# A change to a kernel

A Trainium2 kernel in raw Bass. Each change is traced through the code before it is run; then its result is given, and at the end why.

## The inputs

From the reference program:

~~~python
kernel_name = 'mk_xattn_ffn_d1_seqx_r4_3e3110'
~~~

The reference program's inputs, by name, type and shape:

~~~text
x: float32 [1, 2048, 256]
ctx_1024: float32 [1, 1601, 256]
L0_xattn_Wq: float32 [256, 256]
L0_xattn_bq: float32 [256]
L0_xattn_Wk: float32 [256, 256]
L0_xattn_bk: float32 [256]
L0_xattn_Wv: float32 [256, 256]
L0_xattn_bv: float32 [256]
L0_xattn_Wo: float32 [256, 256]
L0_xattn_bo: float32 [256]
L0_ffn_W_in: float32 [256, 1024]
L0_ffn_b_in: float32 [1024]
L0_ffn_W_out: float32 [1024, 256]
L0_ffn_b_out: float32 [256]
~~~

## The kernel

This version passes the check below. Parts that the changes do not touch are left out, as marked.

~~~python
import concourse.bass as bass
from concourse import mybir
from contextlib import ExitStack
import numpy as np
T = 2048
TC = 1601
D = 256
FF = 1024
NA, NB = 128, 16
NS, NG, NJ = 64, 16, 4
NM = 32
TOPK = int(2 * np.log(T))
AF = TC // NB
def shape_tables():
# ... lines 15 to 20 left out
    U = np.zeros((NS, NM, NB, 2))
    V = np.zeros((NS, NM, NB, 2))
# ... lines 23 to 44 left out
    UR, UI, W = np.zeros_like(U), np.zeros_like(U), np.zeros_like(V)
# ... lines 46 to 53 left out
    out = {
# ... lines 55 to 58 left out
        "FR": np.concatenate([F.reshape(NA, NG, NJ, 2).transpose(2, 1, 3, 0).reshape(NS, 256), np.zeros((64, 256))], 0),
        "J": np.repeat(np.eye(NJ), NM, axis=0),
        "JT": np.concatenate([np.repeat(np.eye(NJ), NM, axis=0).T, np.zeros((124, 128))], 0),
# ... lines 62 to 67 stand in the diff
    for k, x in out.items():
        at[k] = (pos, pos + x.shape[1])
        pos += x.shape[1]
    return np.concatenate(list(out.values()), 1).astype(np.float32), at, ind.reshape(1, -1).astype(np.float32)
def build(nc, x, ctx_in, wq, wk, wvT, wo, winT, wout, cols, rows, tab, indrow, out, at):
    f32, bf16, f16 = mybir.dt.float32, mybir.dt.bfloat16, mybir.dt.float16
    ALU, ACT, AX = mybir.AluOpType, mybir.ActivationFunctionType, mybir.AxisListType
    MAGIC = 12582912.0
    TAKEN, PAST = -3.3e38, -3.0e38
    NCONST = tab.shape[1]
    es = ExitStack()
    with es:
        SL = 4096
        arena = es.enter_context(nc.sbuf_tensor("arena", [128, 9 * SL], f32))
        def slot(n, cols=SL, skip=0):
            return arena[:, n * SL + skip:n * SL + skip + cols]
        xs = slot(0)
        cx = slot(1)
        xh = slot(2)
        xt = slot(3)
        BU = slot(4, 2048).rearrange("p (g c) -> p g c", g=NG)
        NM_ = slot(4, 2048, 2048).rearrange("p (g c) -> p g c", g=NG)
        indb = slot(4, 2048, 2048)
        ct = slot(5)
        kt = slot(6)
        qt = slot(7)
        wraw = slot(8)
        H = arena[:, 1 * SL:5 * SL].rearrange("p (f t) -> p f t", f=8)
        Hhi = arena[:, 6 * SL:8 * SL].bitcast(f16).rearrange("p (f t) -> p f t", f=8)
        Hlo5 = slot(5).bitcast(f16).rearrange("p (f t) -> p f t", f=4)
        Hlo8 = slot(8).bitcast(f16).rearrange("p (f t) -> p f t", f=4)
        yhi = slot(5, 2048).bitcast(bf16).rearrange("p (h t) -> p h t", h=2)
        ylo = slot(5, 2048, 2048).bitcast(bf16).rearrange("p (h t) -> p h t", h=2)
        def sb(name, shape, dt=f32):
            return es.enter_context(nc.sbuf_tensor(name, shape, dt))
        tabs = sb("tabs", [128, NCONST])
        def tb(name, p=128):
            return tabs[0:p, at[name][0]:at[name][1]]
        def tb3(name):
            return tb(name).rearrange("p (g c) -> p g c", g=NG)
# ... lines 108 to 110 left out
        bvb = sb("bvb", [128, 2, 128])
        winq = sb("winq", [128, 2, FF], bf16)
        woutq = sb("woutq", [128, 8, D], f16)
# ... lines 114 to 140 stand in the diff
        ss1, ss2 = small(8), small(8)
        ym, hm, am, yb, hb = small(4), small(16), small(1), small(1), small(1)
        ysc, hsc, sc1, sc2 = small(1), small(1), small(8), small(1)
        a1, a2, a3 = small(1, 1), small(1, 1), small(1, 1)
        ones = sb("ones", [128, 128])
        identb = sb("identb", [128, 128], bf16)
        ps = es.enter_context(nc.psum_tensor("ps", [128, 8, 512], f32))
        def sem(name):
            return es.enter_context(nc.semaphore(name))
# ... lines 150 to 178 stand in the diff
            "KP": lambda i: [(S["kt_ready"], i + 1)],
            "XD": lambda i: [(S["xt_a" if i % 2 == 0 else "xt_d"], i // 2 + 1)],
# ... lines 181 to 187 left out
            "ME": lambda i: [(S["mean_ready"], 1)],
            "VF": lambda i: [(S["vv_ready"], i + 1)],
# ... lines 190 to 197 stand in the diff
            "IV": lambda i: [(S["x2_ready"], i + 1)],
            "TY": lambda i: [(S["yt_ready"], i + 1)],
            "AM1": lambda i: [(S["a1_ready"], 1)],
            "AM2": lambda i: [(S["ysc_ready"], 1)],
# ... lines 202 to 207 stand in the diff
        def filled(eng, stage, i):
            eng.wait_ge(S["pe"], nth[stage, i] + 1)
        def take_bank(pe, stage, i):
            n = nth[stage, i]
            if n >= 8:
                prev, k = order[n - 8]
                for s, v in emptied[prev](k):
                    pe.wait_ge(s, v)
            return ps[:, n % 8, :]
        block = es.enter_context(nc.Block())
        @block.sync
        def _(sp):
# ... lines 220 to 227 left out
            x3 = x[0].rearrange("(a b) d -> a (b d)", b=NB)
            for i in range(4):
                sp.dma_start(xs[:, 1024 * i:1024 * i + 1024], x3[:, 1024 * i:1024 * i + 1024]).then_inc(ld_xs[i], 16)
            sp.dma_start(indb, indrow[0:1, :].to_broadcast([128, 2048])).then_inc(S["ld_ind"], 16)
            sp.dma_start(wq_s[:], wq.rearrange("(h p) n -> p h n", p=128)).then_inc(S["ld_wq"], 16)
            sp.dma_start(wvT_s[:], wvT.rearrange("(h p) n -> p h n", p=128)).then_inc(S["ld_wv"], 16)
            sp.dma_start(wo_s[:], wo.rearrange("(h p) n -> p h n", p=128)).then_inc(S["ld_wv"], 16)
            sp.dma_start(tabs[:, at["UT"][0]:NCONST], tab[:, at["UT"][0]:NCONST]).then_inc(S["ld_tab"], 16)
            sp.dma_start(rowv[:], rows[0:1, :].to_broadcast([128, 2 * D])).then_inc(S["ld_row"], 16)
            sp.dma_start(wraw[:, 0:2048].rearrange("p (f d) -> p f d", f=8),
                         winT.rearrange("(f p) d -> p f d", p=128)).then_inc(S["ld_win"], 16)
            sp.dma_start(wraw[:, 2048:4096].rearrange("p (f d) -> p f d", f=8),
# ... lines 240 to 260 stand in the diff
        def _(pool):
# ... lines 262 to 268 stand in the diff
            pool.wait_ge(S["ld_tab"], 16)
            g.tensor_copy(identb[:], tb("I")).then_inc(S["identb_ready"], 1)
            pool.wait_ge(S["identb_ready"], 1)
            for j in range(NJ):
                q = slice(32 * j, 32 * j + 32)
                g.tensor_copy(BU[q, :, q], tb3("UT")[q]).then_inc(S["bu_ready"], 1)
# ... lines 275 to 277 left out
            x3 = xs.rearrange("p (b d) -> p b d", b=NB)
            g.tensor_tensor(x3, x3, rowv[:, 0:D].unsqueeze(1).to_broadcast([128, NB, D]), ALU.add).then_inc(S["xb_ready"], 1)
            pool.wait_ge(S["xb_ready"], 1)
# ... lines 281 to 290 stand in the diff
            return v[:, 4 * bq:4 * bq + 4]
        @block.scalar
        def _(act):
            a = nc.scalar
            linked = [0]
            def link(ins_):
                linked[0] += 1
                ins_.then_inc(S["act_link"], 1)
                act.wait_ge(S["act_link"], linked[0])
# ... lines 300 to 311 left out
            for i in range(8):
# ... lines 313 to 320 left out
                else:
                    a.copy(dst, src).then_inc(S["qt_ready"], 1)
            for i in range(4):
                filled(act, "GR", i)
                for j in (0, 1):
                    q = slice(32 * j, 32 * j + 32)
                    ins_ = a.copy(gram[q, 4 * i:4 * i + 4, :],
                                  bank("GR", i).rearrange("p (g c) -> p g c", g=4)[q, :, q])
                ins_.then_inc(S["gram_a"], 1)
            filled(act, "WVO", 0)
            a.copy(wvo[:].rearrange("p h n -> p (h n)"), bank("WVO", 0)).then_inc(S["wvo_ready"], 1)
            filled(act, "BVO", 0)
# ... lines 333 to 366 stand in the diff
                c, f = n // 8, n % 8
# ... lines 368 to 378 stand in the diff
            linked = [0]
            def link(ins_):
                linked[0] += 1
                ins_.then_inc(S["dve_link"], 1)
                dve.wait_ge(S["dve_link"], linked[0])
            x3 = xs.rearrange("p (b d) -> p b d", b=NB)
# ... lines 385 to 400 left out
            def newton(lo, hi):
                r, n_, w = rs[:, lo:hi], nt[:, lo:hi], mv[:, lo:hi, 1]
                link(v.tensor_tensor(n_, r, r, ALU.mult))
                link(v.scalar_tensor_tensor(out=n_, in0=w, scalar=1e-5, in1=n_, op0=ALU.add, op1=ALU.mult))
                link(v.tensor_scalar(n_, n_, -0.5, 1.5, ALU.mult, ALU.add))
                link(v.tensor_tensor(r, r, n_, ALU.mult))
# ... lines 407 to 451 left out
            link(v.tensor_tensor(pr1, bank("UU", 0).rearrange("p (g c) -> p g c", g=NG), tb3("U"), ALU.mult))
# ... lines 453 to 455 left out
            def vproj(i):
                filled(dve, "VP", i)
                for k in range(2):
                    gg = 2 * i + k
                    ins_ = v.scalar_tensor_tensor(out=xh[:, 256 * gg:256 * gg + 256], in0=bvo[:],
                                                  scalar=tb("IND")[:, gg:gg + 1],
                                                  in1=bank("VP", i)[:, 256 * k:256 * k + 256],
# ... lines 463 to 499 stand in the diff
            link(v.tensor_tensor(pr2, tb3("W"), r2.unsqueeze(2).to_broadcast([128, NG, 32]), ALU.mult))
            dve.wait_ge(S["nz_ready"], 1)
            for j in range(NJ):
                q = slice(32 * j, 32 * j + 32)
# ... lines 504 to 539 stand in the diff
            link(v.reduce_max(a2, bank("AM1", 0)[0:1, 0:128], AX.X))
            v.tensor_scalar(a2, a2, 1e-8, None, ALU.max).then_inc(S["a1_ready"], 1)
# ... lines 542 to 546 left out
            v.tensor_scalar(sc1, wx, yb, None, ALU.mult).then_inc(S["ysc_ready"], 1)
            dve.wait_ge(S["yt_ready"], 8)
            yt3 = qt.rearrange("p (h t) -> p h t", h=2)
            def y_round(c):
                v.tensor_scalar(scr[:, c, :].rearrange("p (h t) -> p h t", h=2), yt3[:, :, 512 * c:512 * c + 512],
                                ysc, MAGIC, ALU.mult, ALU.add).then_inc(S["yu_ready"], 1)
            y_round(0)
            for c in range(4):
# ... lines 555 to 564 stand in the diff
                ins_ = v.tensor_reduce(hm[:, n:n + 1], H[:, f:f + 2, 512 * c:512 * c + 512], AX.XY, ALU.max,
                                       apply_absolute_value=True)
            link(ins_)
            v.reduce_max(am, hm, AX.X).then_inc(S["hm_ready"], 1)
# ... lines 569 to 572 left out
            link(v.tensor_copy(hb, bank("HM2", 0)[:, 0:1]))
            link(v.reciprocal(hsc, hb))
# ... lines 575 to 610 stand in the diff
            F = tb("F")
            def done(ins_):
                ins_.then_inc(S["pe"], 1)
# ... lines 614 to 636 left out
            for i in range(8):
# ... lines 638 to 641 left out
                for k in range(4):
                    b = 4 * bq + k
                    last = t.matmul(o[:, 128 * k:128 * k + 128], xh[:, 256 * b + 128 * h:256 * b + 128 * h + 128],
# ... lines 645 to 647 left out
            pe.wait_ge(S["xt_a"], 4)
            pe.wait_ge(S["xt_d"], 4)
            for i in range(8):
                h, c = i // 4, i % 4
                o = take_bank(pe, "QP", i)
# ... lines 653 to 669 stand in the diff
            for h in range(2):
                for k in range(2):
                    last = t.matmul(o[:, 256 * h:256 * h + 256], wvT_s[:, k, 128 * h:128 * h + 128], wo_s[:, k, :],
                                    start=(k == 0), stop=(k == 1))
            done(last)
            pe.wait_ge(S["bvb_ready"], 1)
            o = take_bank(pe, "BVO", 0)
# ... lines 677 to 682 stand in the diff
            o = take_bank(pe, "UU", 0)
            for g in range(NG):
                last = t.matmul(o[:, 32 * g:32 * g + 32], BU[:, g, :], gram[:, g, :], start=True, stop=True)
            done(last)
            def vproj(i):
                o = take_bank(pe, "VP", i)
                for m in range(2):
                    for k in range(2):
                        c0 = 2048 * k + 128 * (2 * i + m)
                        last = t.matmul(o[:, 256 * m:256 * m + 256], ct[:, c0:c0 + 128], wvo[:, k, :],
                                        start=(k == 0), stop=(k == 1))
                done(last)
            pe.wait_ge(S["wvo_ready"], 1)
            vproj(0)
            vproj(1)
# ... lines 698 to 714 stand in the diff
                    g = 2 * i + m
# ... lines 716 to 721 stand in the diff
            pe.wait_ge(S["wg_ready"], 1)
            o = take_bank(pe, "WG2", 0)
            done(t.matmul(o[:, 0:1], ones[0:1, :], a1, start=True, stop=True))
            for h in range(2):
                o = take_bank(pe, "WB", h).bitcast(bf16)
# ... lines 727 to 748 stand in the diff
                    g = 2 * i + m
# ... lines 750 to 762 stand in the diff
                        b = 2 * i + m
                        last = t.transpose(o[:, 256 * h + 128 * m:256 * h + 128 * m + 128],
                                           kt[:, 256 * b + 128 * h:256 * b + 128 * h + 128], tb("I"))
                done(last)
            pe.wait_ge(S["am_ready"], 1)
            o = take_bank(pe, "AM1", 0)
            done(t.transpose(o[0:1, 0:128], am, tb("I")))
            pe.wait_ge(S["a1_ready"], 1)
            o = take_bank(pe, "AM2", 0)
            done(t.matmul(o[:, 0:1], ones[0:1, :], a2, start=True, stop=True))
            pe.wait_ge(S["winq_ready"], 2)
            for n in range(32):
                c, f = n // 8, n % 8
                if f == 0:
                    pe.wait_ge(S["yq_ready"], c + 1)
                o = take_bank(pe, "M1", n)
                first = True
                for k in range(2):
                    for part in (yhi, ylo):
                        last = t.matmul(o, winq[:, k, 128 * f:128 * f + 128], part[:, k, 512 * c:512 * c + 512],
# ... lines 783 to 786 left out
            o = take_bank(pe, "HM1", 0)
            done(t.transpose(o[0:1, 0:128], am, tb("I")))
# ... lines 789 to 805 stand in the diff
    from concourse.bass_utils import run_bass_kernel_spmd
    def cols(v):
# ... lines 808 to 824 left out
~~~

## The check

Each version is built for the chip and then run in the instruction-level simulator with its race detector on. The run must end, and the outputs must be finite and agree with the reference within bounds. A version can fail by a data race, a semaphore race, a deadlock, NaN or inf, wrong values, a read of memory that it has not written, or a refusal by the build. The simulator fills memory that was never written with NaN and refuses most reads of bytes that still belong to an earlier tile. The race detector takes semaphore waits and drains, with what follows from them, as order. Queue order serves between TensorE's matmuls and transposes, except in the row-tile case below; on another engine it does not order a compute instruction's write after an earlier compute instruction's read, whatever the distance. It also counts as data races, when nothing orders them, two engines on one PSUM bank and 32-partition quadrant, reads included; two matmuls from different row tiles of one tiling mode into one bank and quadrant; and two Pool instructions in which different Q7 cores both read or both write the same 16 partitions, the cores being counted from each operand's start partition. A wait on an engine's compute instruction covers its earlier compute instructions. Most reads of SBUF or PSUM bytes last written under another tensor's name are refused, padding included.

## Change 1, to the kernel above

~~~diff
--- before.py
+++ after.py
@@ -62,6 +62,8 @@
         "UR": by_row(UR), "UI": by_row(UI), "V": by_row(V), "W": by_row(W),
         "FT": F.transpose(1, 2, 0).reshape(128, NA),
         "I": np.eye(128),
+        "L": np.triu(np.ones((128, 128)), 1),
+        "DK": np.concatenate([np.kron(np.eye(NB), np.ones((1, NB))), np.zeros((112, 256))], 0),
         "FS": F.reshape(NA, NG, NJ, 2).transpose(0, 3, 2, 1).reshape(NA, 128),
     }
     at, pos = {}, 0
@@ -114,27 +116,33 @@
         colv = sb("colv", [128, 14])
         rowv = sb("rowv", [128, 2 * D])
         scr = sb("scr", [128, 4, 1024])
-        winq_t = scr[:, 2, :].bitcast(bf16).rearrange("p (f d) -> p f d", f=8)
+        scr16 = scr[:].rearrange("p n c -> p (n c)").bitcast(mybir.dt.int16)\
+                      .rearrange("p (n c two) -> p n c two", n=4, two=2)[:, :, :, 0]
+        winq_t = wraw[:, 0:1024].bitcast(bf16).rearrange("p (f d) -> p f d", f=8)
         wtmp = scr[:, 3, 0:D]
         gram = scr[:, 0, 0:512].rearrange("p (g c) -> p g c", g=NG)
         pr1 = scr[:, 0, 512:1024].rearrange("p (g c) -> p g c", g=NG)
         pr2 = scr[:, 1, 0:512].rearrange("p (g c) -> p g c", g=NG)
         in4 = scr[0:NJ, 1, 512:1024]
-        rowA, rowB = slot(6, T + 8)[0:1], slot(7, T + 8)[0:1]
         ins = sb("ins", [NS, NM])
-        sm = sb("sm", [128, 512])
+        sm = sb("sm", [128, 640])
         sq = [0]
         def small(n, p=128):
             sq[0] += n
             return sm[0:p, sq[0] - n:sq[0]]
-        eps, one, negM = small(1), small(1), small(1)
+        eps, one, posM = small(1), small(1), small(1)
         bq128 = small(2)
         st = small(96).rearrange("p (b k) -> p b k", b=NB)
         mv = small(32).rearrange("p (b k) -> p b k", b=NB)
-        sd, rs, nt = small(16), small(16), small(16)
-        ab, mean, sel, ex, wu, wn = (small(16) for _ in range(6))
-        negmx, zr, rz = small(1), small(1), small(1)
-        m8a, m8b = small(8), small(8)
+        sd, rs, nt, nmr = small(16), small(16), small(16), small(16)
+        warm = small(2)
+        ab, mean, ex, wn, eq, pre, gone = (small(16) for _ in range(7))
+        negmx, zr, rz, eqrow, neq = (small(1) for _ in range(5))
+        m16 = small(16, NB)
+        v16, exv, eqv = small(16), small(16), small(16)
+        cand = scr[0:NB, 2, 0:256]
+        left = scr[0:NB, 2, 256:256 + 128]
+        left2 = scr[:, 2, 512:512 + 256]
         r1, r2 = small(16), small(16)
         wx, wm, wom = small(8), small(8), small(8)
         rf, wg, rwg = small(8), small(1), small(1)
@@ -150,29 +158,27 @@
         names = ("ld_F ld_wk ld_ind ld_wq ld_x ld_tab ld_wv ld_win ld_wout ld_col ld_row "
                  "pe dve_link act_link pool_const bu_ready xb_ready x2b_ready nz_ready "
                  "xh_ready kt_ready qt_ready wvo_ready bvo_ready bvb_ready gram_a gram_d ab_ready p2_ready in4_ready "
-                 "ins_in mean_ready row_in row_ready sel_in mx_ready ex_ready zr_ready wn_ready "
-                 "w1_ready w4_in vh_ready vv_ready w2_ready nm_d nm_p os_a os_d x2_ready sd_ready "
-                 "var_ready y_ready yt_ready am_ready a1_ready ysc_ready wintq_ready winq_ready "
+                 "ins_in mean_ready cand_ready v16_ready ex_ready zr_ready eq_ready wn_ready "
+                 "w1_ready w4_in vh_ready vv_ready w2_ready nm_ready os_a os_d x2_ready sd_ready "
+                 "var_ready rs_ready y_a y_d yt_ready am_ready a1_ready ysc_ready wintq_ready winq_ready "
                  "wom_ready wg_ready rf_ready yu_ready yhi_ready yq_ready h_ready hm_ready ha_ready hsc_ready "
-                 "hu_ready hp_ready hhi_ready hq_ready o_ready out_done ct_a ct_d xt_a xt_d bq_ready past_ready identb_ready").split()
+                 "hu_ready hp_ready hhi_ready hq_ready o_ready out_done ct_a ct_d xt_a xt_d bq_ready identb_ready").split()
         S = {n: sem(n) for n in names}
         ld_ctx = [sem(f"ld_ctx{i}") for i in range(5)]
         ld_xs = [sem(f"ld_x{i}") for i in range(4)]
         spec_in = [sem(f"spec_in{i}") for i in range(8)]
-        out_sem = [sem(f"out{i}") for i in range(8)]
+        spec_sw = [sem(f"spec_sw{i}") for i in range(4)]
         order = []
         order += [("CD", i) for i in range(8)] + [("KP", i) for i in range(8)]
         order += [("XD", i) for i in range(8)] + [("QP", i) for i in range(8)]
-        order += [("GR", i) for i in range(4)] + [("WVO", 0), ("BVO", 0), ("UU", 0)]
-        order += [("VP", i) for i in range(0, 2)] + [("IN", 0)]
-        order += [("VP", i) for i in range(2, 6)] + [("ME", 0)]
-        order += [("VP", i) for i in range(6, 8)] + [("VF", i) for i in range(8)]
-        order += [("WG1", 0), ("WG2", 0), ("WB", 0), ("WB", 1)]
-        order += [("MX", 0), ("ZZ", 0), ("W1", 0), ("W2", 0)]
+        order += [("WVO", 0), ("BVO", 0)] + [("GR", i) for i in range(4)] + [("UU", 0)]
+        order += [("VP", 0), ("VP", 1), ("IN", 0), ("VP", 2), ("VP", 3), ("ME", 0), ("TM", 0), ("VP", 4), ("BC", 0)]
+        order += [("VP", 5), ("EQ", 0), ("VP", 6), ("W1", 0), ("VP", 7), ("VF", 0), ("VF", 1), ("W2", 0)]
+        order += [("VF", i) for i in range(2, 8)] + [("WG1", 0), ("WG2", 0), ("WB", 0), ("WB", 1)]
         order += [("OO", i) for i in range(8)] + [("IV", i) for i in range(8)]
         order += [("TY", i) for i in range(8)] + [("AM1", 0), ("AM2", 0)]
         order += [("M1", i) for i in range(32)] + [("HM1", 0), ("HM2", 0)]
-        order += [("M2", i) for i in range(8)]
+        order += [("M2", i) for i in range(16)]
         nth = {u: n for n, u in enumerate(order)}
         emptied = {
             "CD": lambda i: [(S["ct_a" if i % 2 == 0 else "ct_d"], i // 2 + 1)],
@@ -190,8 +196,9 @@
             "WG1": lambda i: [(S["wg_ready"], 1)],
             "WG2": lambda i: [(S["rf_ready"], 1)],
             "WB": lambda i: [(S["winq_ready"], i + 1)],
-            "MX": lambda i: [(S["ex_ready"], 1)],
-            "ZZ": lambda i: [(S["wn_ready"], 1)],
+            "TM": lambda i: [(S["cand_ready"], 1)],
+            "BC": lambda i: [(S["v16_ready"], 1)],
+            "EQ": lambda i: [(S["wn_ready"], 1)],
             "W1": lambda i: [(S["w1_ready"], 1)],
             "W2": lambda i: [(S["w2_ready"], 1)],
             "OO": lambda i: [(S["os_a" if i % 2 == 0 else "os_d"], i // 2 + 1)],
@@ -202,6 +209,7 @@
             "M1": lambda i: [(S["h_ready"], i + 1)],
             "HM1": lambda i: [(S["ha_ready"], 1)],
             "HM2": lambda i: [(S["hsc_ready"], 1)],
+            "M2": lambda i: [(S["o_ready"], i + 1)],
         }
         def bank(stage, i):
             return ps[:, nth[stage, i] % 8, :]
@@ -240,21 +248,17 @@
                          wout.rearrange("(f p) d -> p f d", p=128)).then_inc(S["ld_wout"], 16)
             sp.wait_ge(S["in4_ready"], 1)
             sp.dma_start(ins[:], in4.rearrange("j (g c) -> j g c", g=NG)).then_inc(S["ins_in"], 16)
-            sp.wait_ge(S["mean_ready"], 1)
-            sp.dma_start(rowA[:, 0:T].rearrange("o (a b) -> o a b", b=NB), mean).then_inc(S["row_in"], 16)
-            sp.wait_ge(S["row_ready"], 1)
-            sp.dma_start(sel, rowA[:, 0:T].rearrange("o (a b) -> o a b", b=NB)).then_inc(S["sel_in"], 16)
             sp.wait_ge(S["w1_ready"], 1)
             sp.dma_start(in4.rearrange("j (g c) -> j g c", g=NG), ins[:]).then_inc(S["w4_in"], 16)
             os3 = cx.rearrange("p (g c) -> p g c", g=NG)
             or3 = ct.rearrange("p (b c) -> p b c", b=NB)
             for i in range(8):
                 sp.wait_ge(S["os_a" if i % 2 == 0 else "os_d"], i // 2 + 1)
-                for g in (2 * i, 2 * i + 1):
+                for g in (2 * i, 2 * i + 1) if i % 2 else (2 * i,):
                     sp.dma_start(or3[8 * g:8 * g + 8], os3[:, g, :]).then_inc(spec_in[i], 16)
             o3 = out[0].rearrange("(a b) d -> a (b d)", b=NB)
             for i in range(8):
-                sp.wait_ge(S["o_ready"], i + 1)
+                sp.wait_ge(S["o_ready"], 2 * i + 2)
                 sp.dma_start(o3[:, 512 * i:512 * i + 512], xs[:, 512 * i:512 * i + 512]).then_inc(S["out_done"], 16)
             sp.wait_ge(S["out_done"], 8 * 16)
         @block.gpsimd
@@ -262,7 +266,7 @@
             g = nc.gpsimd
             g.memset(ones[:], 1.0)
             g.memset(one, 1.0)
-            g.memset(negM, -MAGIC)
+            g.memset(posM, MAGIC)
             g.memset(eps, 1e-5)
             g.memset(BU, 0.0).then_inc(S["pool_const"], 1)
             pool.wait_ge(S["pool_const"], 1)
@@ -281,10 +285,13 @@
             pool.wait_ge(S["kt_ready"], 8)
             g.memset(NM_, 0.0).then_inc(S["nz_ready"], 1)
             pool.wait_ge(S["nz_ready"], 1)
-            pool.wait_ge(S["gram_a"], 4)
-            g.memset(rowA[:, T:T + 8], PAST).then_inc(S["past_ready"], 1)
-            pool.wait_ge(S["past_ready"], 1)
-            pool.wait_ge(S["y_ready"], 4)
+            for i in range(0, 8, 2):
+                pool.wait_ge(S["os_a"], i // 2 + 1)
+                gg = 2 * i + 1
+                g.dma_start(ct[8 * gg:8 * gg + 8, :].rearrange("p (b c) -> p b c", b=NB),
+                            cx.rearrange("p (g c) -> p g c", g=NG)[:, gg, :]).then_inc(spec_sw[i // 2], 16)
+            pool.wait_ge(S["y_a"], 4)
+            pool.wait_ge(S["y_d"], 4)
             g.tensor_tensor(x3, x3, rowv[:, D:2 * D].unsqueeze(1).to_broadcast([128, NB, D]), ALU.add).then_inc(S["x2b_ready"], 1)
         def spread(buf, h, bq):
             v = buf[:, h * 2048:(h + 1) * 2048].rearrange("p (s b r) -> p b s r", b=NB, r=2)
@@ -333,34 +340,54 @@
             a.copy(bvo[:], bank("BVO", 0)[:, 0:D]).then_inc(S["bvo_ready"], 1)
             filled(act, "IN", 0)
             a.copy(in4, bank("IN", 0)[0:NJ, :]).then_inc(S["in4_ready"], 1)
+            a.activation(warm[:, 0:1], one, ACT.Exp)
+            act.wait_ge(S["v16_ready"], 1)
+            link(a.mul(negmx, v16[:, 0:1], -1.0))
+            a.activation(exv[:, 0:TOPK], v16[:, 0:TOPK], ACT.Exp, bias=negmx, accum_out=zr)
+            a.activation(ex, mean, ACT.Exp, bias=negmx).then_inc(S["ex_ready"], 1)
+            filled(act, "W1", 0)
+            act.wait_ge(S["ins_in"], 16)
+            a.copy(ins[:].rearrange("s (b r) -> s r b", r=2), bank("W1", 0)[0:NS, 0:32].rearrange("s (r b) -> s r b", r=2))\
+             .then_inc(S["w1_ready"], 1)
             for i in range(8):
                 filled(act, "VF", i)
                 a.copy(xt[:, 512 * i:512 * i + 512], bank("VF", i)).then_inc(S["vv_ready"], 1)
             for i in range(2):
                 filled(act, "WB", i)
                 a.copy(winq[:, i, :], bank("WB", i).bitcast(bf16)).then_inc(S["winq_ready"], 1)
-            filled(act, "MX", 0)
-            link(a.mul(negmx, bank("MX", 0)[:, 0:1], -1.0))
-            a.activation(ex, mean, ACT.Exp, bias=negmx).then_inc(S["ex_ready"], 1)
-            filled(act, "W1", 0)
-            act.wait_ge(S["ins_in"], 16)
-            a.copy(ins[:].rearrange("s (b r) -> s r b", r=2), bank("W1", 0)[0:NS, 0:32].rearrange("s (r b) -> s r b", r=2))\
-             .then_inc(S["w1_ready"], 1)
             for i in range(0, 8, 2):
                 filled(act, "OO", i)
                 a.copy(cx[:, 512 * i:512 * i + 512], bank("OO", i)).then_inc(S["os_a"], 1)
-            act.wait_ge(S["var_ready"], 2)
-            a.activation(sd[:, 0:8], mv[:, 0:8, 1], ACT.Sqrt, bias=eps).then_inc(S["sd_ready"], 1)
-            act.wait_ge(S["var_ready"], 3)
-            a.activation(sd[:, 8:16], mv[:, 8:16, 1], ACT.Sqrt, bias=eps).then_inc(S["sd_ready"], 1)
-            for i in range(8):
-                filled(act, "TY", i)
-                a.copy(qt.rearrange("p (h t) -> p h t", h=2)[:, :, 256 * i:256 * i + 256],
-                       bank("TY", i).rearrange("p (h t) -> p h t", h=2)).then_inc(S["yt_ready"], 1)
+            x3 = xs.rearrange("p (b d) -> p b d", b=NB)
+            y3 = kt.rearrange("p (b d) -> p b d", b=NB)
+            def transposed(k):
+                for i in (2 * k, 2 * k + 1):
+                    filled(act, "TY", i)
+                    a.copy(qt.rearrange("p (h t) -> p h t", h=2)[:, :, 256 * i:256 * i + 256],
+                           bank("TY", i).rearrange("p (h t) -> p h t", h=2)).then_inc(S["yt_ready"], 1)
+            def normalise(k):
+                act.wait_ge(S["rs_ready"], k + 1)
+                for b in (4 * k, 4 * k + 1):
+                    ins_ = a.activation(y3[:, b, :], x3[:, b, :], ACT.Identity, bias=nmr[:, b:b + 1], scale=rs[:, b:b + 1])
+                ins_.then_inc(S["y_a"], 1)
+            for k in range(4):
+                for i in (2 * k, 2 * k + 1):
+                    filled(act, "IV", i)
+                    a.copy(xs[:, 512 * i:512 * i + 512], bank("IV", i)).then_inc(S["x2_ready"], 1)
+                act.wait_ge(S["x2_ready"], 2 * k + 2)
+                act.wait_ge(S["var_ready"], k + 2)
+                a.activation(sd[:, 4 * k:4 * k + 4], mv[:, 4 * k:4 * k + 4, 1], ACT.Sqrt, bias=eps).then_inc(S["sd_ready"], 1)
+                if k >= 1:
+                    normalise(k - 1)
+                if k >= 2:
+                    transposed(k - 2)
+            normalise(3)
+            transposed(2)
+            transposed(3)
+            a.activation(warm[:, 1:2], one, ACT.Gelu)
             for c in range(4):
                 act.wait_ge(S["yu_ready"], c + 1)
-                a.activation(yhi[:, :, 512 * c:512 * c + 512],
-                             scr[:, c, :].rearrange("p (h t) -> p h t", h=2), ACT.Identity, bias=negM)\
+                a.copy(yhi[:, :, 512 * c:512 * c + 512], scr16[:, c, :].rearrange("p (h t) -> p h t", h=2))\
                  .then_inc(S["yhi_ready"], 1)
             act.wait_ge(S["ysc_ready"], 1)
             for n in range(32):
@@ -368,11 +395,25 @@
                 filled(act, "M1", n)
                 a.activation(H[:, f, 512 * c:512 * c + 512], bank("M1", n), ACT.Gelu,
                              bias=colv[:, 6 + f:7 + f], scale=sc1[:, f:f + 1]).then_inc(S["h_ready"], 1)
+            act.wait_ge(S["hsc_ready"], 1)
+            def rounded(n):
+                c, f = n // 4, 2 * (n % 4)
+                if n >= 4:
+                    act.wait_ge(S["hq_ready"], n - 3)
+                a.activation(scr[:, n % 4, :].rearrange("p (f t) -> p f t", f=2), H[:, f:f + 2, 512 * c:512 * c + 512],
+                             ACT.Identity, bias=posM, scale=hsc).then_inc(S["hu_ready"], 1)
+            def high(n):
+                c, f = n // 4, 2 * (n % 4)
+                act.wait_ge(S["hu_ready"], n + 1)
+                for k in range(2):
+                    ins_ = a.mul(Hhi[:, f + k, 512 * c:512 * c + 512], scr16[:, n % 4, 512 * k:512 * k + 512],
+                                 rf[:, f + k:f + k + 1])
+                ins_.then_inc(S["hhi_ready"], 1)
+            rounded(0)
             for n in range(16):
-                c, f = n // 4, 2 * (n % 4)
-                act.wait_ge(S["hp_ready"], n + 1)
-                a.copy(Hhi[:, f:f + 2, 512 * c:512 * c + 512],
-                       scr[:, n % 4, :].rearrange("p (f t) -> p f t", f=2)).then_inc(S["hhi_ready"], 1)
+                if n < 15:
+                    rounded(n + 1)
+                high(n)
         @block.vector
         def _(dve):
             v = nc.vector
@@ -463,37 +504,45 @@
                                                   op0=ALU.mult, op1=ALU.add)
                 ins_.then_inc(S["vh_ready"], 1)
             dve.wait_ge(S["bvo_ready"], 1)
-            for i in range(6):
+            for i in range(4):
                 vproj(i)
             filled(dve, "ME", 0)
             v.tensor_copy(mean, bank("ME", 0)[:, 0:NB]).then_inc(S["mean_ready"], 1)
-            for i in range(6, 8):
-                vproj(i)
-            dve.wait_ge(S["row_in"], 16)
-            link(v.max(m8a[0:1, :], rowA[:, 0:T]))
-            dve.wait_ge(S["past_ready"], 1)
-            link(v.match_replace(rowB[:, :], m8a[0:1, :], rowA[:, :], TAKEN))
-            link(v.max(m8b[0:1, :], rowB[:, 0:T]))
-            link(v.memset(m8b[0:1, TOPK - 8:8], PAST))
-            v.match_replace(rowA[:, :], m8b[0:1, :], rowB[:, :], TAKEN).then_inc(S["row_ready"], 1)
-            filled(dve, "WG1", 0)
-            v.reduce_max(a1, bank("WG1", 0)[0:1, 0:128], AX.X).then_inc(S["wg_ready"], 1)
-            filled(dve, "WG2", 0)
-            link(v.tensor_copy(wg, bank("WG2", 0)[:, 0:1]))
-            link(v.reciprocal(rwg, wg))
-            v.tensor_scalar(rf, wom, rwg, None, ALU.mult).then_inc(S["rf_ready"], 1)
-            dve.wait_ge(S["sel_in"], 16)
+            filled(dve, "TM", 0)
+            tm = bank("TM", 0)[0:NB, 0:128]
+            link(v.max(m16[:, 0:8], tm))
+            link(v.match_replace(left, m16[:, 0:8], tm, TAKEN))
+            link(v.max(m16[:, 8:16], left))
+            v.tensor_tensor(cand.rearrange("p (k i) -> p k i", k=NB), m16.unsqueeze(1).to_broadcast([NB, NB, NB]),
+                            tb("DK", NB).rearrange("p (k i) -> p k i", k=NB), ALU.mult).then_inc(S["cand_ready"], 1)
+            vproj(4)
+            filled(dve, "BC", 0)
+            bc = bank("BC", 0)[:, 0:256]
+            link(v.max(v16[:, 0:8], bc))
+            link(v.match_replace(left2, v16[:, 0:8], bc, TAKEN))
+            v.max(v16[:, 8:16], left2).then_inc(S["v16_ready"], 1)
+            dve.wait_ge(S["v16_ready"], 1)
+            last_v = v16[:, TOPK - 1:TOPK]
+            link(v.tensor_scalar(eq, mean, last_v, None, ALU.is_equal))
+            v.reduce_sum(eqrow, eq, AX.X).then_inc(S["eq_ready"], 1)
+            link(v.tensor_scalar(eqv[:, 0:TOPK], v16[:, 0:TOPK], last_v, None, ALU.is_equal))
+            link(v.reduce_sum(neq, eqv[:, 0:TOPK], AX.X))
+            vproj(5)
             dve.wait_ge(S["ex_ready"], 1)
-            link(v.tensor_scalar(sel, sel, 0.5 * (TAKEN + PAST), None, ALU.is_le))
-            link(v.tensor_tensor(wu, sel, ex, ALU.mult))
-            v.reduce_sum(zr, wu, AX.X).then_inc(S["zr_ready"], 1)
-            filled(dve, "ZZ", 0)
-            link(v.reciprocal(rz, bank("ZZ", 0)[:, 0:1]))
-            v.tensor_scalar(wn, wu, rz, None, ALU.mult).then_inc(S["wn_ready"], 1)
+            link(v.reciprocal(rz, zr))
+            filled(dve, "EQ", 0)
+            link(v.tensor_tensor_scan(pre, ones[:, 0:NB], eq, bank("EQ", 0)[:, 0:1], ALU.mult, ALU.add))
+            link(v.scalar_tensor_tensor(out=gone, in0=pre, scalar=neq, in1=eq, op0=ALU.is_le, op1=ALU.mult))
+            link(v.scalar_tensor_tensor(out=gone, in0=mean, scalar=last_v, in1=gone, op0=ALU.is_gt, op1=ALU.add))
+            v.scalar_tensor_tensor(out=wn, in0=gone, scalar=rz, in1=ex, op0=ALU.mult, op1=ALU.mult)\
+             .then_inc(S["wn_ready"], 1)
+            vproj(6)
+            vproj(7)
             filled(dve, "W2", 0)
             w2 = bank("W2", 0).rearrange("p (g c) -> p g c", g=NG)
             v.tensor_tensor(pr1, w2, tb3("UR"), ALU.mult)
-            link(v.tensor_tensor(pr2, w2, tb3("UI"), ALU.mult))
+            v.tensor_tensor(pr2, w2, tb3("UI"), ALU.mult).then_inc(S["w2_ready"], 1)
+            dve.wait_ge(S["w2_ready"], 1)
             v.tensor_reduce(r1, pr1, AX.X, ALU.add)
             link(v.tensor_reduce(r2, pr2, AX.X, ALU.add))
             v.tensor_tensor(pr1, tb3("V"), r1.unsqueeze(2).to_broadcast([128, NG, 32]), ALU.mult)
@@ -504,36 +553,50 @@
                 dst = NM_[q, :, q].rearrange("p g (r b) -> p g b r", r=2)
                 ins_ = v.tensor_tensor(dst, pr1[q].rearrange("p g (b r) -> p g b r", r=2),
                                        pr2[q].rearrange("p g (b r) -> p g b r", r=2), ALU.add)
-            ins_.then_inc(S["w2_ready"], 1)
+            ins_.then_inc(S["nm_ready"], 1)
+            filled(dve, "WG1", 0)
+            v.reduce_max(a1, bank("WG1", 0)[0:1, 0:128], AX.X).then_inc(S["wg_ready"], 1)
+            filled(dve, "WG2", 0)
+            link(v.tensor_copy(wg, bank("WG2", 0)[:, 0:1]))
+            link(v.reciprocal(rwg, wg))
+            v.tensor_scalar(rf, wom, rwg, None, ALU.mult).then_inc(S["rf_ready"], 1)
             for i in range(1, 8, 2):
                 filled(dve, "OO", i)
                 v.tensor_copy(cx[:, 512 * i:512 * i + 512], bank("OO", i)).then_inc(S["os_d"], 1)
             y3 = kt.rearrange("p (b d) -> p b d", b=NB)
-            dve.wait_ge(S["xb_ready"], 1)
-            for half in range(2):
-                for i in range(4 * half, 4 * half + 4):
-                    filled(dve, "IV", i)
-                    v.tensor_tensor(xs[:, 512 * i:512 * i + 512], bank("IV", i), xs[:, 512 * i:512 * i + 512], ALU.add)\
-                     .then_inc(S["x2_ready"], 1)
+            def statistics(k):
+                for i in (2 * k, 2 * k + 1):
                     dve.wait_ge(S["x2_ready"], i + 1)
                     for b in (2 * i, 2 * i + 1):
                         ins_ = v.bn_stats(st[:, b, :], x3[:, b, :])
                 link(ins_)
-                for b in range(8 * half, 8 * half + 8):
+                for b in range(4 * k, 4 * k + 4):
                     ins_ = v.bn_aggr(mv[:, b, :], st[:, b, :])
                 ins_.then_inc(S["var_ready"], 1)
-            for half in range(2):
-                dve.wait_ge(S["sd_ready"], 2 + half)
-                link(v.reciprocal(rs[:, 8 * half:8 * half + 8], sd[:, 8 * half:8 * half + 8]))
-                newton(8 * half, 8 * half + 8)
-                for b in range(8 * half, 8 * half + 8):
+            def normalise(k):
+                q = slice(4 * k, 4 * k + 4)
+                dve.wait_ge(S["sd_ready"], 2 + k)
+                link(v.reciprocal(rs[:, q], sd[:, q]))
+                newton(4 * k, 4 * k + 4)
+                v.scalar_tensor_tensor(out=nmr[:, q], in0=mv[:, q, 0], scalar=-1.0, in1=rs[:, q],
+                                       op0=ALU.mult, op1=ALU.mult).then_inc(S["rs_ready"], 1)
+                for b in (4 * k + 2, 4 * k + 3):
                     ins_ = v.tensor_scalar(y3[:, b, :], x3[:, b, :], mv[:, b, 0:1], rs[:, b:b + 1], ALU.subtract, ALU.mult)
-                    if b % 4 == 3:
-                        k = b // 4
-                        ins_.then_inc(S["y_ready"], 1)
-                        dve.wait_ge(S["y_ready"], k + 1)
-                        ins_ = v.tensor_reduce(ym[:, k:k + 1], y3[:, 4 * k:4 * k + 4, :].rearrange("p b d -> p (b d)"), AX.X, ALU.max,
-                                               apply_absolute_value=True)
+                ins_.then_inc(S["y_d"], 1)
+            def largest(k):
+                dve.wait_ge(S["y_a"], k + 1)
+                dve.wait_ge(S["y_d"], k + 1)
+                return v.tensor_reduce(ym[:, k:k + 1], y3[:, 4 * k:4 * k + 4, :].rearrange("p b d -> p (b d)"), AX.X,
+                                       ALU.max, apply_absolute_value=True)
+            for k in range(4):
+                statistics(k)
+                if k >= 1:
+                    normalise(k - 1)
+                if k >= 2:
+                    largest(k - 2)
+            normalise(3)
+            largest(2)
+            ins_ = largest(3)
             link(ins_)
             v.reduce_max(am, ym, AX.X).then_inc(S["am_ready"], 1)
             filled(dve, "AM1", 0)
@@ -555,10 +618,8 @@
                 if c < 3:
                     y_round(c + 1)
                 dve.wait_ge(S["yhi_ready"], c + 1)
-                v.scalar_tensor_tensor(out=ylo[:, :, 512 * c:512 * c + 512],
-                                       in0=scr[:, c, :].rearrange("p (h t) -> p h t", h=2), scalar=MAGIC,
-                                       in1=yhi[:, :, 512 * c:512 * c + 512],
-                                       op0=ALU.subtract, op1=ALU.subtract).then_inc(S["yq_ready"], 1)
+                v.tensor_tensor(ylo[:, :, 512 * c:512 * c + 512], scr16[:, c, :].rearrange("p (h t) -> p h t", h=2),
+                                yhi[:, :, 512 * c:512 * c + 512], ALU.subtract).then_inc(S["yq_ready"], 1)
             for n in range(16):
                 c, f = n // 4, 2 * (n % 4)
                 dve.wait_ge(S["h_ready"], 2 * n + 2)
@@ -575,36 +636,28 @@
             link(v.tensor_scalar(hsc, hsc, 32767.0, None, ALU.mult))
             link(v.tensor_scalar(sc2, hb, 1.0 / 32767.0, 1.0 / 127.0, ALU.mult, ALU.mult))
             v.tensor_scalar(sc2, sc2, wg, None, ALU.mult).then_inc(S["hsc_ready"], 1)
-            def lo_of(n):
+            def low(n):
                 c, f = n // 4, 2 * (n % 4)
                 dve.wait_ge(S["hhi_ready"], n + 1)
                 part = (Hlo5 if f < 4 else Hlo8)[:, f % 4:f % 4 + 2, 512 * c:512 * c + 512]
-                v.tensor_tensor(part, scr[:, n % 4, :].rearrange("p (f t) -> p f t", f=2),
-                                Hhi[:, f:f + 2, 512 * c:512 * c + 512], ALU.subtract).then_inc(S["hq_ready"], 1)
-            def final(i):
-                filled(dve, "M2", i)
-                v.scalar_tensor_tensor(out=xs[:, 512 * i:512 * i + 512], in0=bank("M2", i), scalar=sc2,
-                                       in1=xs[:, 512 * i:512 * i + 512], op0=ALU.mult, op1=ALU.add)\
+                for k in range(2):
+                    ins_ = v.scalar_tensor_tensor(out=part[:, k, :], in0=scr16[:, n % 4, 512 * k:512 * k + 512],
+                                                  scalar=rf[:, f + k:f + k + 1], in1=Hhi[:, f + k, 512 * c:512 * c + 512],
+                                                  op0=ALU.mult, op1=ALU.subtract)
+                ins_.then_inc(S["hq_ready"], 1)
+            def final(b):
+                filled(dve, "M2", b)
+                v.scalar_tensor_tensor(out=xs[:, 256 * b:256 * b + 256], in0=bank("M2", b)[:, 0:256], scalar=sc2,
+                                       in1=xs[:, 256 * b:256 * b + 256], op0=ALU.mult, op1=ALU.add)\
                  .then_inc(S["o_ready"], 1)
             dve.wait_ge(S["x2b_ready"], 1)
             for n in range(16):
-                c, f = n // 4, 2 * (n % 4)
-                if n >= 4:
-                    dve.wait_ge(S["hq_ready"], n - 3)
-                u = scr[:, n % 4, :]
-                link(v.tensor_scalar(u.rearrange("p (f t) -> p f t", f=2), H[:, f:f + 2, 512 * c:512 * c + 512],
-                                     hsc, MAGIC, ALU.mult, ALU.add))
-                v.tensor_scalar(u[:, 0:512], u[:, 0:512], MAGIC, rf[:, f:f + 1], ALU.subtract, ALU.mult)
-                v.tensor_scalar(u[:, 512:1024], u[:, 512:1024], MAGIC, rf[:, f + 1:f + 2], ALU.subtract, ALU.mult)\
-                 .then_inc(S["hp_ready"], 1)
-                if n >= 1:
-                    lo_of(n - 1)
-                if n % 4 == 3 and n > 4:
-                    final(2 * (n // 4) - 2)
-                    final(2 * (n // 4) - 1)
-            lo_of(15)
-            final(6)
-            final(7)
+                low(n)
+                if n >= 8 and n % 4 == 3:
+                    for b in range(n - 11, n - 7):
+                        final(b)
+            for b in range(8, 16):
+                final(b)
         @block.tensor
         def _(pe):
             t = nc.tensor
@@ -653,17 +706,6 @@
                 for k in range(2):
                     last = t.matmul(o, wq_s[:, k, 128 * h:128 * h + 128], xt[:, 2048 * k + 512 * c:2048 * k + 512 * c + 512],
                                     start=(k == 0), stop=(k == 1))
-                done(last)
-            pe.wait_ge(S["kt_ready"], 8)
-            pe.wait_ge(S["qt_ready"], 8)
-            for i in range(4):
-                o = take_bank(pe, "GR", i)
-                for m in range(4):
-                    g = 4 * i + m
-                    for k in range(2):
-                        c0 = 2048 * k + 128 * g
-                        last = t.matmul(o[:, 128 * m:128 * m + 128], kt[:, c0:c0 + 128], qt[:, c0:c0 + 128],
-                                        start=(k == 0), stop=(k == 1))
                 done(last)
             pe.wait_ge(S["ld_wv"], 32)
             o = take_bank(pe, "WVO", 0)
@@ -677,6 +719,17 @@
             for k in range(2):
                 last = t.matmul(o[:, 0:D], bvb[:, k, :], wo_s[:, k, :], start=(k == 0), stop=(k == 1))
             done(last)
+            pe.wait_ge(S["kt_ready"], 8)
+            pe.wait_ge(S["qt_ready"], 8)
+            for i in range(4):
+                o = take_bank(pe, "GR", i)
+                for m in range(4):
+                    g = 4 * i + m
+                    for k in range(2):
+                        c0 = 2048 * k + 128 * g
+                        last = t.matmul(o[:, 128 * m:128 * m + 128], kt[:, c0:c0 + 128], qt[:, c0:c0 + 128],
+                                        start=(k == 0), stop=(k == 1))
+                done(last)
             pe.wait_ge(S["bu_ready"], NJ)
             pe.wait_ge(S["gram_a"], 4)
             pe.wait_ge(S["gram_d"], 4)
@@ -698,17 +751,33 @@
             pe.wait_ge(S["ab_ready"], 1)
             o = take_bank(pe, "IN", 0)
             done(t.matmul(o[0:NJ, :], tb("J"), pr2.rearrange("p g c -> p (g c)"), start=True, stop=True))
-            for i in range(2, 6):
-                vproj(i)
+            vproj(2)
+            vproj(3)
             pe.wait_ge(S["ins_in"], 16)
             o = take_bank(pe, "ME", 0)
             for r in range(2):
                 last = t.matmul(o[:, 0:NB], tb("FR", NS)[:, 128 * r:128 * r + 128], ins[:, r:NM:2],
                                 start=(r == 0), stop=(r == 1))
             done(last)
-            for i in range(6, 8):
-                vproj(i)
-            for i in range(8):
+            pe.wait_ge(S["mean_ready"], 1)
+            o = take_bank(pe, "TM", 0)
+            done(t.transpose(o[0:NB, 0:128], mean, tb("I")))
+            vproj(4)
+            pe.wait_ge(S["cand_ready"], 1)
+            o = take_bank(pe, "BC", 0)
+            done(t.matmul(o[:, 0:256], ones[0:NB, :], cand, start=True, stop=True))
+            vproj(5)
+            pe.wait_ge(S["eq_ready"], 1)
+            o = take_bank(pe, "EQ", 0)
+            done(t.matmul(o[:, 0:1], tb("L"), eqrow, start=True, stop=True))
+            vproj(6)
+            pe.wait_ge(S["wn_ready"], 1)
+            o = take_bank(pe, "W1", 0)
+            for r in range(2):
+                last = t.matmul(o[0:NS, 16 * r:16 * r + 16], tb("FS")[:, NS * r:NS * r + NS], wn, start=True, stop=True)
+            done(last)
+            vproj(7)
+            def vspec(i):
                 pe.wait_ge(S["vh_ready"], i + 1)
                 o = take_bank(pe, "VF", i)
                 for m in range(2):
@@ -716,6 +785,13 @@
                     last = t.matmul(o[:, 256 * m:256 * m + 256], BU[:, g, :], xh[:, 256 * g:256 * g + 256],
                                     start=True, stop=True)
                 done(last)
+            vspec(0)
+            vspec(1)
+            pe.wait_ge(S["w4_in"], 16)
+            o = take_bank(pe, "W2", 0)
+            done(t.matmul(o, tb("JT", NJ), in4, start=True, stop=True))
+            for i in range(2, 8):
+                vspec(i)
             pe.wait_ge(S["wom_ready"], 1)
             o = take_bank(pe, "WG1", 0)
             done(t.transpose(o[0:1, 0:128], wg, tb("I")))
@@ -727,22 +803,8 @@
                 for f in range(8):
                     last = t.transpose(o[:, 128 * f:128 * f + 128], winq_t[:, f, 128 * h:128 * h + 128], identb[:])
                 done(last)
-            pe.wait_ge(S["row_ready"], 1)
-            o = take_bank(pe, "MX", 0)
-            done(t.matmul(o[:, 0:1], ones[0:1, :], m8a[0:1, 0:1], start=True, stop=True))
-            pe.wait_ge(S["zr_ready"], 1)
-            o = take_bank(pe, "ZZ", 0)
-            done(t.matmul(o[:, 0:1], ones[:], zr, start=True, stop=True))
-            pe.wait_ge(S["wn_ready"], 1)
-            o = take_bank(pe, "W1", 0)
-            for r in range(2):
-                last = t.matmul(o[0:NS, 16 * r:16 * r + 16], tb("FS")[:, NS * r:NS * r + NS], wn, start=True, stop=True)
-            done(last)
-            pe.wait_ge(S["w4_in"], 16)
-            o = take_bank(pe, "W2", 0)
-            done(t.matmul(o, tb("JT", NJ), in4, start=True, stop=True))
             pe.wait_ge(S["vv_ready"], 8)
-            pe.wait_ge(S["w2_ready"], 1)
+            pe.wait_ge(S["nm_ready"], 1)
             for i in range(8):
                 o = take_bank(pe, "OO", i)
                 for m in range(2):
@@ -750,13 +812,19 @@
                     last = t.matmul(o[:, 256 * m:256 * m + 256], NM_[:, g, :], xt[:, 256 * g:256 * g + 256],
                                     start=True, stop=True)
                 done(last)
-            for i in range(8):
-                pe.wait_ge(spec_in[i], 32)
+            pe.wait_ge(S["xb_ready"], 1)
             for i in range(8):
                 o = take_bank(pe, "IV", i)
-                done(t.matmul(o, tb("FT"), ct[:, 512 * i:512 * i + 512], start=True, stop=True))
-            for i in range(8):
-                pe.wait_ge(S["y_ready"], i // 2 + 1)
+                t.matmul(o, tb("I"), xs[:, 512 * i:512 * i + 512], start=True, stop=False)
+            for i in range(8):
+                pe.wait_ge(spec_in[i], 32 if i % 2 else 16)
+            for i in range(4):
+                pe.wait_ge(spec_sw[i], 16)
+            for i in range(8):
+                done(t.matmul(bank("IV", i), tb("FT"), ct[:, 512 * i:512 * i + 512], start=False, stop=True))
+            for i in range(8):
+                pe.wait_ge(S["y_a"], i // 2 + 1)
+                pe.wait_ge(S["y_d"], i // 2 + 1)
                 o = take_bank(pe, "TY", i)
                 for h in range(2):
                     for m in range(2):
@@ -789,17 +857,17 @@
             pe.wait_ge(S["ha_ready"], 1)
             o = take_bank(pe, "HM2", 0)
             done(t.matmul(o[:, 0:1], ones[0:1, :], a3, start=True, stop=True))
-            for i in range(8):
-                pe.wait_ge(S["hq_ready"], 4 * (i // 2) + 4)
-                o = take_bank(pe, "M2", i)
-                for m in range(2):
-                    b = 2 * i + m
-                    for f in range(8):
-                        for part in range(2):
-                            w = Hhi[:, f] if part == 0 else (Hlo5 if f < 4 else Hlo8)[:, f % 4]
-                            last = t.matmul(o[:, 256 * m:256 * m + 256], w[:, 128 * b:128 * b + 128], woutq[:, f, :],
-                                            start=(f == 0 and part == 0), stop=(f == 7 and part == 1))
-                done(last)
+            for c in range(4):
+                o = [take_bank(pe, "M2", 4 * c + k) for k in range(4)]
+                for f in range(8):
+                    pe.wait_ge(S["hq_ready"], 4 * c + f // 2 + 1)
+                    for k in range(4):
+                        t0 = 128 * (4 * c + k)
+                        low = (Hlo5 if f < 4 else Hlo8)[:, f % 4]
+                        t.matmul(o[k][:, 0:256], Hhi[:, f, t0:t0 + 128], woutq[:, f, :], start=(f == 0), stop=False)
+                        last = t.matmul(o[k][:, 0:256], low[:, t0:t0 + 128], woutq[:, f, :], start=False, stop=(f == 7))
+                        if f == 7:
+                            done(last)
 def kernel(x, ctx_1024, L0_xattn_Wq, L0_xattn_bq, L0_xattn_Wk, L0_xattn_bk, L0_xattn_Wv, L0_xattn_bv,
            L0_xattn_Wo, L0_xattn_bo, L0_ffn_W_in, L0_ffn_b_in, L0_ffn_W_out, L0_ffn_b_out):
     import concourse.bacc as bacc
~~~

### Trace

1. The hunks, in order.
 - Tables: `L` (128 columns) and `DK` (256) are added behind `UT`.
 - Buffers: `scr16` is an int16 view of `scr`. `winq_t` moves to `wraw[:, 0:1024]`, `rowA`/`rowB` go, and `sm` grows to 640. `cand`, `left` and `left2` sit in `scr` plane 2.
 - Semaphores, `order`, `emptied`: TM, BC and EQ replace MX and ZZ, and M2 has 16 units.
 - SP and Pool: four spectrum DMAs move to Pool.
 - ACT: exp earlier, `xs` written from IV, half of the normalisation, `rounded`/`high`.
 - DVE: top-k by candidates, `statistics`/`normalise`/`largest`, `low`/`final`.
 - PE: new order, split IV accumulation, M2 over four banks.

2. `sm` width. 3+2+96+32+64+2 = 199; seven 16s and five 1s give 316; `m16` 332; three 16s 380; `r1, r2` 412; `wx, wm, wom` 436; `rf, wg, rwg` 446; the remaining printed calls end at 499. 640 holds them. SBUF grows by 1536 + 512 bytes per partition. The full total depends on declarations left out.

3. Bank numbers. WVO 32, BVO 33, GR 34–37, UU 38, VP0 39, VP1 40, IN 41, VP2 42, VP3 43, ME 44, TM 45, VP4 46, BC 47, VP5 48, EQ 49, VP6 50, W1 51, VP7 52, VF0–1 53–54, W2 55, VF2–7 56–61, WG1 62, WG2 63, WB 64–65, OO 66–73, IV 74–81, TY 82–89, AM 90–91, M1 92–123, HM 124–125, M2 126–141. PE calls `done` in this order, so `filled` thresholds match.

4. Can the top-k chain cycle? PE: ME, TM, VP4, BC, VP5, EQ, VP6, W1, VP7, VF0, VF1, W2. DVE: `vproj(4)` follows `cand_ready`; `v16_ready` and `eq_ready` precede `vproj(5)`; then it waits `ex_ready`. ACT gives `ex_ready` after only `v16_ready`. PE issues VP6 before it waits for `wn_ready`; DVE consumes VP6 after. BC reuses VP0's bank, W1 VP3's, VF0 TM's, W2 BC's: all emptied earlier. SP's `w4_in` needs `w1_ready`, which ACT gives before any VF copy. No cycle in this stretch.

5. WVO/BVO before GR: PE now waits `bvb_ready` ahead of GR. The producer of `bvb` is left out, so whether it needs GR cannot be read here.

6. Is the selection right? TOPK = int(15.249) = 15. TM gives `[16,128]`; two `max` around `match_replace` give each row's top 16, enough for a global top 15. `cand` puts row p's 16 values in block p through `DK`, zeros elsewhere; `ones[0:NB, :]` sums them, so each column is one value plus zeros, broadcast to 128 partitions with all 256 columns filled. `last_v` is the 15th value. `eq` compares `mean` with it; a value added to zeros stays itself, so long as fp32 products by 1 are kept.

7. Ties: `L` is strictly upper, so as stationary operand it sums `eqrow` over lower partitions. The scan computes `1*state + eq` from that count; `pre <= neq` keeps the first `neq` equals. `gone` then adds `mean > last_v`. The sum `zr` is `accum_out` over 15 exps, identical on every partition. The weights hold. Operands: the VectorE instructions take at most one PSUM tensor; `tm` with `m16` and the EQ column as a scalar are allowed kinds.

8. Same-engine hazards there: each dependent DVE step follows a `link` or a wait. `cand` follows a link on `m16[:, 8:16]`. `dve.wait_ge(S["v16_ready"], 1)` stands before `last_v` is read. On ACT, `negmx` is linked; `ex_ready` on the later activation also covers `zr`. `mean` reaches ACT through `v16_ready`, which follows it on DVE.

9. `ins`: ACT rewrites it after `filled(act, "W1", 0)`; PE issued ME's reads before W1, so they are done. In W2, `w2_ready` on the second product covers `pr1` too, and the link on `r2` precedes rewriting `pr1`. OO now waits `nm_ready`, incremented on the last `NM_` write.

10. `winq_t` in place: block f is written at columns 128f..128f+128 while its source is 256f onward. f=0 touches only its own source, f=1 touches block 0, f=7 (896..1024) block 3; ascending order is safe if each source is first read into `wtmp`. The writing loop is left out.

11. Spectrum DMAs: SP sends g=0,2,3,4,6,7,...; Pool sends gg=1,5,9,13. `spec_in` reaches 16 for even i and 32 for odd; `spec_sw[0..3]` reach 16. PE waits for all. `ct` was last read by VP7, ahead of OO, so the writes are ordered.

12. IV in two halves: does another start hit the bank in between? Eight banks, one group each, `start=True` then `start=False`; nothing else is issued between. As the Trainium skill's PSUM page states, a matmul without the first flag adds where the written bit is set, so x plus the inverse results. PE waits `xb_ready` before reading `xs`; ACT overwrites `xs[512i]` only after the second matmul's count, past the read.

13. Does the ACT/DVE pipeline close? k=0: ACT copies IV0–1, waits `var_ready` 2, from `statistics(0)`; `sd_ready` 2. k=1: DVE `statistics(1)`, then `normalise(0)` on `sd_ready` 2, `rs_ready` 1, which ACT's `normalise(0)` takes. k=2: `largest(0)` needs `y_a` 1, given at ACT's k=1; `transposed(0)` needs TY0–1, whose banks were IV0–1. At the end ACT `normalise(3)` takes `rs_ready` 4. No cycle. ACT's own read of `xs` is covered by `x2_ready` 2k+2. Pool's later add waits `y_a` 4 and `y_d` 4, hence after every reader.

14. `scr16`: 12582912 + n has low 16 bits n modulo 65536, so int16 returns n for |n| ≤ 32767. `hsc` carries 32767.0. The line giving `ysc` is left out, so the y range is not shown; bf16 high plus remainder is exact for 16 bits.

15. FFN tail: `rounded(n)` for n≥4 waits `hq_ready` n-3, so `low(n-4)`, which itself waited for `high(n-4)`, is done with that plane. n=0..3 follow `hsc_ready`, behind all `scr` reads of y. `high` waits `hu_ready` n+1. Hhi overwrites `kt`/`qt` after PE and DVE finished with them; Hlo5 overwrites y after HM2.

16. M2: c=0 takes banks after `h_ready` 27–30. For f, `hq_ready` 4c+f//2+1 covers both Hhi and low. c=2 needs `o_ready` 1–4, from `final(0..3)` at n=11, which needs only c=0, i.e. `hq_ready` 4. c=3 needs 5–8, from n=15. Finals 8–15 follow; SP's last wait is `o_ready` 16. It ends.

17. Weighing: no printed line shows a race, cycle or wrong index. The riskiest new access is ACT's overwrite of `xs` while PE feeds it into open IV groups, closed by `filled(act, "IV", i)`. Remaining risk lies in left-out lines (`bvb`, the `winq_t` loop, `ysc`, space). A pass is forecast.

Verdict before the run: it passes the check (chance of passing: 77 in 100).

### Result

The version passed the check.

## Why change 1 passed

A near version failed with a data race:

~~~text
PsumBankConflict: PSUM bank conflict (core 0): Activation READ(ps) and the earlier DVE READ(ps) both use PSUM bank 2, partitions 0-31, and nothing orders them: the earlier instruction is DVE instruction #175 and engine Activation is only synchronized with DVE instructions through #173.
Prior Instruction I-751 : DVE BNStats out=[dt.float32@sm_set+11:[[640, 128], [1, 6]]] in=[dt.float32@ps_set+1280:[[4096, 128], [1, 256]]]  update:S[st_ready]++1
Current Instruction I-250 : ACT TensorCopy wait:S[pe]>=75 out=[dt.float32@arena_set:[[36864, 128], [1, 512]]] in=[dt.float32@ps_set+1024:[[4096, 128], [1, 512]]]  update:S[x2_ready]++1
~~~

From that version to this one:

~~~diff
--- before.py
+++ after.py
@@ -161,5 +161,5 @@
                  "ins_in mean_ready cand_ready v16_ready ex_ready zr_ready eq_ready wn_ready "
                  "w1_ready w4_in vh_ready vv_ready w2_ready nm_ready os_a os_d x2_ready sd_ready "
-                 "var_ready st_ready rs_ready y_a y_d yt_ready am_ready a1_ready ysc_ready wintq_ready winq_ready "
+                 "var_ready rs_ready y_a y_d yt_ready am_ready a1_ready ysc_ready wintq_ready winq_ready "
                  "wom_ready wg_ready rf_ready yu_ready yhi_ready yq_ready h_ready hm_ready ha_ready hsc_ready "
                  "hu_ready hp_ready hhi_ready hq_ready o_ready out_done ct_a ct_d xt_a xt_d bq_ready identb_ready").split()
@@ -203,5 +203,5 @@
             "W2": lambda i: [(S["w2_ready"], 1)],
             "OO": lambda i: [(S["os_a" if i % 2 == 0 else "os_d"], i // 2 + 1)],
-            "IV": lambda i: [(S["x2_ready"], i + 1), (S["st_ready"], i + 1)],
+            "IV": lambda i: [(S["x2_ready"], i + 1)],
             "TY": lambda i: [(S["yt_ready"], i + 1)],
             "AM1": lambda i: [(S["a1_ready"], 1)],
@@ -567,9 +567,8 @@
             def statistics(k):
                 for i in (2 * k, 2 * k + 1):
-                    filled(dve, "IV", i)
-                    for m in range(2):
-                        ins_ = v.bn_stats(st[:, 2 * i + m, :], bank("IV", i)[:, 256 * m:256 * m + 256])
-                    ins_.then_inc(S["st_ready"], 1)
-                dve.wait_ge(S["st_ready"], 2 * k + 2)
+                    dve.wait_ge(S["x2_ready"], i + 1)
+                    for b in (2 * i, 2 * i + 1):
+                        ins_ = v.bn_stats(st[:, b, :], x3[:, b, :])
+                link(ins_)
                 for b in range(4 * k, 4 * k + 4):
                     ins_ = v.bn_aggr(mv[:, b, :], st[:, b, :])
@@ -582,5 +581,4 @@
                 v.scalar_tensor_tensor(out=nmr[:, q], in0=mv[:, q, 0], scalar=-1.0, in1=rs[:, q],
                                        op0=ALU.mult, op1=ALU.mult).then_inc(S["rs_ready"], 1)
-                dve.wait_ge(S["x2_ready"], 2 * k + 2)
                 for b in (4 * k + 2, 4 * k + 3):
                     ins_ = v.tensor_scalar(y3[:, b, :], x3[:, b, :], mv[:, b, 0:1], rs[:, b:b + 1], ALU.subtract, ALU.mult)
~~~

Each `IV` bank now holds x plus the inverse transform, and two engines need that sum: ACT copies it to `xs`, and DVE takes its statistics. The fragile place is where DVE reads it.

In this version DVE executes `dve.wait_ge(S["x2_ready"], i + 1)` and then runs `bn_stats` on `x3[:, b, :]`, which is SBUF. ACT is the only engine that reads the bank, so `"IV": lambda i: [(S["x2_ready"], i + 1)]` is a complete release before TY reuses it.

The near version put `filled(dve, "IV", i)` there and read `bank("IV", i)[:, 256 * m:256 * m + 256]`. ACT's copy waits for the same PE count, so neither reader waits for the other. `st_ready` in `emptied` held back only PE.

The message names this pair. ACT waits for `S[pe]>=75`, which is unit 74, `IV` 0, bank 74 % 8 = 2, and reads from `ps_set+1024`. `BNStats` reads from `ps_set+1280`, the second half of that bank.

The deciding rule is the check's: two engines on one bank and quadrant race, reads included. The Trainium skill's PSUM page says the same of the chip, naming ScalarE reads against VectorE reads.

The trace in hindsight. The forecast was right. Steps 12 and 13 decided it: the open groups, ACT's `filled(act, "IV", i)` and the `x2_ready` chain. Step 3's numbering is confirmed by the near run: `IV` 0 is unit 74, hence `pe>=75` and bank 2.

Neither step asked which engines read an `IV` bank, and DVE's wait on `x2_ready` in `statistics` was never quoted. That was the place nearest to failure.

Step 16 is false in "SP's last wait is `o_ready` 16": the last is `sp.wait_ge(S["out_done"], 8 * 16)`, 128.

Steps 5, 10 and 14 stopped at left-out lines (`bvb`, the `winq_t` loop, `ysc`), and step 2 left the space total open. The pass settles these for the simulator.

To carry over. When a change gives a PSUM result a second consumer on another engine, check that one engine alone reads each 32-partition quadrant of the bank, or that a semaphore orders the two readers; a shared wait on the matmul and a bank-release list order each reader only against PE.
